# A change to a kernel

A Trainium2 kernel in Tile for eight cores. Each change is traced through the code before it is run; then its result is given, and at the end why.

## The inputs

From the reference program:

~~~python
kernel_name = 'mk_xattn_ffn_d1_seqx_r8_c86f24'
~~~

The reference program's inputs, by name, type and shape, before any split over the cores:

~~~text
x: bfloat16 [16, 128, 256]
ctx_1024: bfloat16 [16, 128, 128]
fside_BxSx2_0: bfloat16 [16, 128, 2]
L0_xattn_Wq: bfloat16 [256, 256]
L0_xattn_Wkv: bfloat16 [128, 512]
L0_xattn_Wout: bfloat16 [256, 256]
L0_xattn_bout: bfloat16 [256]
L0_ffn_gate_w: bfloat16 [256, 8]
L0_ffn_gate_b: bfloat16 [8]
L0_ffn_w1: bfloat16 [8, 256, 1024]
L0_ffn_b1: bfloat16 [8, 1024]
L0_ffn_w2: bfloat16 [8, 1024, 256]
L0_ffn_b2: bfloat16 [8, 256]
~~~

## The kernel

This version passes the check below.

~~~python
import numpy as np
import ml_dtypes
import concourse.bass as bass
import concourse.tile as tile
from concourse import mybir
BF = mybir.dt.bfloat16
F32 = mybir.dt.float32
I32 = mybir.dt.int32
I16 = mybir.dt.int16
U32 = mybir.dt.uint32
ACTF = mybir.ActivationFunctionType
ALU = mybir.AluOpType
ENG = mybir.EngineType
ALL = ("core_a", "core_b", "hbm")
T = 256
OFF = 256
BOUT = 8
def input_shard_spec():
    return {
        "x": (ALL, None, None),
        "ctx_1024": (ALL, None, None),
        "fside_BxSx2_0": (ALL, None, None),
    }
def _constants():
    p = np.arange(128)
    ident = np.eye(128)
    before = (p[:, None] < p[None, :]).astype(np.float64) - OFF * ident
    hsel = (p[:, None] // 8 == np.arange(16)[None, :]).astype(np.float64)
    headmask = ((p[:, None] % 32) // 8 == np.arange(4)[None, :]).astype(np.float64)
    cb = np.concatenate([ident, before, hsel, headmask], axis=1).astype(ml_dtypes.bfloat16)
    expand = np.zeros((16, 2, 2, 128))
    for c in range(2):
        for b in range(2):
            for d in range(128):
                pf = (d % 8) // 2
                sign = 1.0 if c == 0 or d % 2 == 1 else -1.0
                expand[c * 8 + b * 4 + pf, c, b, d] = sign
    expand = expand.reshape(16, 512).astype(ml_dtypes.bfloat16)
    turn = np.zeros((2, 2, 4, 2))
    turn[0, :, :, 0] = 1.0 / (2 * np.pi)
    turn[0, :, :, 1] = 0.01 / (2 * np.pi)
    turn[1, 0] = 0.25
    cf = np.concatenate([turn.reshape(-1), np.arange(8), [-0.5, -0.5]])
    cf = np.broadcast_to(cf, (128, cf.size)).astype(np.float32)
    cf = np.ascontiguousarray(cf).view(ml_dtypes.bfloat16)
    return np.ascontiguousarray(np.concatenate([cf, cb], axis=1)), expand
def kernel(tc, ins, outs):
    nc = tc.nc
    out = outs[0]
    cb_np, ex_np = _constants()
    cb_d = nc.inline_tensor(cb_np, name="const_bf")
    ex_d = nc.inline_tensor(ex_np, name="const_ex")
    mm = nc.tensor.matmul
    V, S, P, G = nc.vector, nc.scalar, nc.tensor, nc.gpsimd
    with (
        tc.sbuf_pool(name="sb", bufs=1) as sb,
        tc.sbuf_pool(name="wk", bufs=2) as wk,
        tc.psum_pool(name="pb", bufs=2) as pbig,
        tc.psum_pool(name="pq", bufs=2) as pq,
        tc.psum_pool(name="pm0", bufs=1) as pm0,
        tc.psum_pool(name="pm1", bufs=1) as pm1,
        tc.manual_schedule(engines={ENG.PE, ENG.Activation, ENG.DVE, ENG.Pool, ENG.SP}),
    ):
        def m0(shape, name, dtype=F32):
            return pm0.tile(shape, dtype, name=name, tag="m0")
        def big(shape, name, dtype=F32):
            return pbig.tile(shape, dtype, name=name, tag="big")
        def m1(shape, name, dtype=F32):
            return pm1.tile(shape, dtype, name=name, tag="m1")
        warm_t = sb.tile([128, 512], BF, name="warm_t")
        V.memset(warm_t[:], 0.0)
        x = sb.tile([128, 2, 256], BF, name="x")
        nc.sync.dma_start(out=x[:], in_=ins["x"].rearrange("b p d -> p b d"))
        pos = sb.tile([128, 4], BF, name="pos")
        nc.sync.dma_start(out=pos[:].rearrange("p (b q) -> p b q", b=2),
                          in_=ins["fside_BxSx2_0"].rearrange("b p d -> p b d"))
        cb = sb.tile([128, 84 + 276], BF, name="cb")
        nc.sync.dma_start(out=cb[:], in_=cb_d[:, :])
        wq = sb.tile([128, 2, 256], BF, name="wq")
        nc.sync.dma_start(out=wq[:], in_=ins["L0_xattn_Wq"].rearrange("(c p) n -> p c n", p=128))
        wkv = sb.tile([128, 512], BF, name="wkv")
        nc.sync.dma_start(out=wkv[:], in_=ins["L0_xattn_Wkv"][:, :])
        ctx = sb.tile([128, 2, 128], BF, name="ctx")
        nc.sync.dma_start(out=ctx[:], in_=ins["ctx_1024"].rearrange("b p d -> p b d"))
        ex = sb.tile([16, 2, 2, 128], BF, name="ex")
        nc.sync.dma_start(out=ex[:].rearrange("p a b d -> p (a b d)"), in_=ex_d[:, :])
        wo = sb.tile([128, 2, 256], BF, name="wo")
        nc.sync.dma_start(out=wo[:], in_=ins["L0_xattn_Wout"].rearrange("(c p) n -> p c n", p=128))
        ones = sb.tile([128, 128], BF, name="ones")
        G.memset(ones[:], 1.0)
        b1 = sb.tile([128, 128], BF, name="b1")
        G.memset(b1[:], 0.0)
        b2 = sb.tile([128, 256], BF, name="b2")
        G.memset(b2[:], 0.0)
        vaug = sb.tile([128, 2, 32, 9], BF, name="vaug")
        V.memset(vaug[:, :, :, 8:9], 1.0)
        gw = sb.tile([128, 2, 8], BF, name="gw")
        gb = sb.tile([128, 8], BF, name="gb")
        boc = sb.tile([128, 2], BF, name="boc")
        G.dma_start(out=gw[:], in_=ins["L0_ffn_gate_w"].rearrange("(c p) n -> p c n", p=128))
        G.dma_start(out=boc[:], in_=ins["L0_xattn_bout"].rearrange("(c p) -> p c", p=128))
        G.dma_start(out=gb[:], in_=ins["L0_ffn_gate_b"][:].unsqueeze(0).to_broadcast([128, 8]))
        G.dma_start(out=b2[BOUT:BOUT + 1, :], in_=ins["L0_xattn_bout"][:].unsqueeze(0))
        nc.sync.dma_start(out=b1[0:64, :], in_=ins["L0_ffn_b1"].rearrange("e (c f) -> (e c) f", f=128))
        nc.sync.dma_start(out=b2[0:8, :], in_=ins["L0_ffn_b2"][:, :])
        w1 = sb.tile([128, 8, 2, 1024], BF, name="w1")
        w2 = sb.tile([128, 8, 8, 256], BF, name="w2")
        for e in range(8):
            nc.sync.dma_start(out=w1[:, e], in_=ins["L0_ffn_w1"][e].rearrange("(c p) f -> p c f", p=128))
            nc.sync.dma_start(out=w2[:, e], in_=ins["L0_ffn_w2"][e].rearrange("(c p) d -> p c d", p=128))
        turn_m = cb[:, 0:32].bitcast(F32)
        turn_a = cb[:, 32:64].bitcast(F32)
        iota8 = cb[:, 64:80].bitcast(F32)
        mhalf = cb[:, 80:84].bitcast(F32)
        ident = cb[:, 84:212]
        before = cb[:, 212:340]
        hsel = cb[:, 340:356]
        hmask = cb[:, 356:360]
        def warm(n, alloc):
            w_p = alloc([128, 512], "w_p")
            for _ in range(n):
                mm(w_p[:], lhsT=warm_t[:, 0:128], rhs=warm_t[:], start=True, stop=True)
        junk = sb.tile([128, 4], F32, name="junk")
        S.activation(out=junk[:, 0:1], in_=warm_t[:, 0:1], func=ACTF.Sin)
        warm(6, m0)
        st = sb.tile([128, 2, 6], F32, name="st")
        mv = sb.tile([128, 2, 2], F32, name="mv")
        rstd = sb.tile([128, 2], F32, name="rstd")
        xn = sb.tile([128, 2, 256], BF, name="xn")
        for b in range(2):
            V.bn_stats(out=st[:, b], in_=x[:, b])
        for b in range(2):
            V.bn_aggr(out=mv[:, b], in_=st[:, b])
        u = sb.tile([128, 16], F32, name="u")
        ui = sb.tile([128, 16], I32, name="ui")
        V.tensor_tensor(out=u[:].rearrange("p (c q f) -> p c q f", c=2, q=4),
                        in0=pos[:].unsqueeze(1).unsqueeze(3).to_broadcast([128, 2, 4, 2]),
                        in1=turn_m.rearrange("p (c q f) -> p c q f", c=2, q=4), op=ALU.mult)
        G.tensor_scalar(out=rstd[:], in0=mv[:, :, 1], scalar1=1e-5, scalar2=None, op0=ALU.add)
        G.tensor_tensor(out=rstd[:], in0=rstd[:], in1=mhalf, op=ALU.pow)
        V.tensor_tensor(out=u[:], in0=u[:], in1=turn_a, op=ALU.add)
        V.tensor_copy(out=ui[:], in_=u[:])
        V.tensor_tensor(out=u[:], in0=u[:], in1=ui[:], op=ALU.subtract)
        V.scalar_tensor_tensor(out=u[:], in0=u[:], scalar=0.5, in1=u[:], op0=ALU.is_gt, op1=ALU.subtract)
        wqs = sb.tile([128, 2, 128, 2], BF, name="wqs")
        wks = sb.tile([128, 128, 2], BF, name="wks")
        wqv = wq[:].rearrange("p c (n t) -> p c n t", t=2)
        wkv_ = wkv[:, 0:256].rearrange("p (n t) -> p n t", t=2)
        cs = sb.tile([128, 16], BF, name="cs")
        for t in range(2):
            S.copy(out=wqs[:, :, :, t], in_=wqv[:, :, :, 1 - t])
        xT = sb.tile([128, 2, 2, 128], BF, name="xT")
        xT_p = m1([128, 4, 128], "xT_p", BF)
        for b in range(2):
            for c in range(2):
                P.transpose(xT_p[:, 2 * b + c], x[:, b, c * 128:(c + 1) * 128], ident)
        S.activation(out=cs[:], in_=u[:], func=ACTF.Sin, scale=-6.283184)
        gmid_p = m0([128, 8], "gmid_p")
        for c in range(2):
            mm(gmid_p[:], lhsT=ones[:], rhs=gw[:, c], start=c == 0, stop=c == 1)
        cm = sb.tile([128, 8], F32, name="cm")
        V.tensor_scalar(out=cm[:], in0=gmid_p[:], scalar1=1.0 / 256, scalar2=None, op0=ALU.mult)
        for t in range(2):
            G.tensor_copy(out=wks[:, :, t], in_=wkv_[:, :, 1 - t])
        hm4 = sb.tile([128, 4, 128], BF, name="hm4")
        G.tensor_copy(out=hm4[:], in_=hmask.unsqueeze(2).to_broadcast([128, 4, 128]))
        bor = sb.tile([128, 2, 128], BF, name="bor")
        G.tensor_copy(out=bor[:], in_=boc[:].unsqueeze(2).to_broadcast([128, 2, 128]))
        brow = sb.tile([128, 128], BF, name="brow")
        G.tensor_copy(out=brow[:], in_=ident[:, BOUT:BOUT + 1].to_broadcast([128, 128]))
        iota = sb.tile([128, 2 * T], I16, name="iota")
        G.iota(iota[:], pattern=[[1, 2 * T]], base=-OFF, channel_multiplier=0)
        slots = sb.tile([128, T], BF, name="slots")
        G.tensor_copy(out=slots[:], in_=iota[:, 0:T])
        wqsf = wqs[:].rearrange("p c n t -> p c (n t)")
        wksf = wks[:].rearrange("p n t -> p (n t)")
        for b in range(2):
            V.tensor_scalar(out=xn[:, b], in0=x[:, b], scalar1=mv[:, b, 0:1], scalar2=rstd[:, b:b + 1],
                            op0=ALU.subtract, op1=ALU.mult)
        gwf = sb.tile([128, 2, 8], F32, name="gwf")
        gwp = sb.tile([128, 2, 2, 8], BF, name="gwp")
        warm(2, big)
        csT_p = m0([16, 128], "csT_p", BF)
        P.transpose(csT_p[:], cs[:], ident)
        csT = sb.tile([16, 128], BF, name="csT")
        S.copy(out=csT[:], in_=csT_p[:])
        xnT = sb.tile([128, 2, 2, 128], BF, name="xnT")
        xnT_p = [pbig.tile([128, 2, 128], BF, name=f"xnT_p{b}", tag="big") for b in range(2)]
        ctxT = sb.tile([128, 2, 128], BF, name="ctxT")
        tab = sb.tile([128, 2, 2, 128], BF, name="tab")
        for c in range(2):
            P.transpose(xnT_p[0][:, c], xn[:, 0, c * 128:(c + 1) * 128], ident)
        V.tensor_copy(out=xnT[:, 0], in_=xnT_p[0][:])
        V.tensor_copy(out=xT[:].rearrange("p b c t -> p (b c t)"), in_=xT_p[:].rearrange("p a t -> p (a t)"))
        ctxT_p = m0([128, 2, 128], "ctxT_p", BF)
        for b in range(2):
            P.transpose(ctxT_p[:, b], ctx[:, b], ident)
        S.copy(out=ctxT[:], in_=ctxT_p[:])
        tab_t = pbig.tile([128, 2, 512], F32, name="tab_p", tag="big")
        tab_p = [tab_t[:, b, 0:256].rearrange("p (c t) -> p c t", c=2) for b in range(2)]
        for c in range(2):
            mm(tab_p[0][:, c], lhsT=ex[:, c, 0], rhs=csT[:], start=True, stop=True)
        S.copy(out=tab[:, :, 0], in_=tab_p[0])
        for c in range(2):
            P.transpose(xnT_p[1][:, c], xn[:, 1, c * 128:(c + 1) * 128], ident)
        V.tensor_copy(out=xnT[:, 1], in_=xnT_p[1][:])
        warm(1, m0)
        for c in range(2):
            mm(tab_p[1][:, c], lhsT=ex[:, c, 1], rhs=csT[:], start=True, stop=True)
        S.copy(out=tab[:, :, 1], in_=tab_p[1])
        S.activation(out=junk[:, 1:2], in_=warm_t[:, 0:1], func=ACTF.Exp)
        rot = [[sb.tile([128, 2, 128], BF, name=f"rot{b}{c}") for c in range(2)] for b in range(2)]
        bd = [[sb.tile([128, 4, 128], BF, name=f"bd{b}{c}") for c in range(2)] for b in range(2)]
        pt = [[sb.tile([128, 16, 128], BF, name=f"pt{b}{c}") for c in range(2)] for b in range(2)]
        sq = [[sb.tile([128, 2, 128], BF, name=f"sq{b}{c}") for c in range(2)] for b in range(2)]
        qkp = {}
        def project(b, c):
            qk_p = qkp[b, c] = pq.tile([128, 2, 2, 128], F32, name="qk_p", tag="qk")
            for s, wq_ in enumerate((wq[:], wqsf)):
                for kc in range(2):
                    mm(qk_p[:, s, 0], lhsT=wq_[:, kc, c * 128:(c + 1) * 128], rhs=xnT[:, b, kc],
                       start=kc == 0, stop=kc == 1)
            for s, wk_ in enumerate((wkv[:, 0:256], wksf)):
                mm(qk_p[:, s, 1], lhsT=wk_[:, c * 128:(c + 1) * 128], rhs=ctxT[:, b], start=True, stop=True)
        rt = {}
        def rope_mult(b, c):
            t1 = rt[b, c] = wk.tile([128, 2, 2, 128], BF, name="t1")
            V.tensor_tensor(out=t1[:], in0=qkp[b, c][:],
                            in1=tab[:, :, b].unsqueeze(2).to_broadcast([128, 2, 2, 128]), op=ALU.mult)
        def rope_add(b, c):
            t1 = rt[b, c]
            V.tensor_tensor(out=rot[b][c][:], in0=t1[:, 0], in1=t1[:, 1], op=ALU.add)
        def rope_spread(b, c):
            V.tensor_tensor(out=bd[b][c][:], in0=rot[b][c][:, 0].unsqueeze(1).to_broadcast([128, 4, 128]),
                            in1=hm4[:], op=ALU.mult)
            G.tensor_tensor(out=sq[b][c][:], in0=rot[b][c][:], in1=rot[b][c][:], op=ALU.mult)
        def scores(i):
            b, c, g2 = i // 4, i // 2 % 2, i % 2
            s_p = pbig.tile([128, 2, 512], F32, name="s_p", tag="big")
            for gg in range(2):
                g = 2 * g2 + gg
                mm(s_p[:, gg], lhsT=rot[b][c][32 * g:32 * g + 32, 1],
                   rhs=bd[b][c][32 * g:32 * g + 32].rearrange("p j t -> p (j t)"), start=True, stop=True)
            S.activation(out=pt[b][c][:, 8 * g2:8 * g2 + 8].rearrange("p h t -> p (h t)"),
                         in_=s_p[:].rearrange("p a n -> p (a n)"), func=ACTF.Exp, scale=float(1.0 / np.sqrt(8.0)))
        def value_projection(b):
            v_p = m1([128, 256], "v_p")
            mm(v_p[:], lhsT=ctxT[:, b], rhs=wkv[:, 256:512], start=True, stop=True)
            return v_p
        def value_copy(b, v_p):
            V.tensor_copy(out=vaug[:, b, :, 0:8], in_=v_p[:].rearrange("p (h d) -> p h d", d=8))
        project(0, 0)
        rope_mult(0, 0)
        rope_add(0, 0)
        project(0, 1)
        woT_p = m1([128, 2, 2, 128], "woT_p", BF)
        for c in range(2):
            for i in range(2):
                P.transpose(woT_p[:, c, i], wo[:, i, c * 128:(c + 1) * 128], ident)
        warm(5, m0)
        woT = sb.tile([128, 2, 256], BF, name="woT")
        S.copy(out=woT[:].rearrange("p c n -> p (c n)"), in_=woT_p[:].rearrange("p c i n -> p (c i n)"))
        V.tensor_tensor(out=gwf[:], in0=gw[:], in1=cm[:].unsqueeze(1).to_broadcast([128, 2, 8]), op=ALU.subtract)
        rope_spread(0, 0)
        V.tensor_copy(out=gwp[:, 0], in_=gwf[:])
        scores(0)
        rope_mult(0, 1)
        V.tensor_tensor(out=gwp[:, 1], in0=gwf[:], in1=gwp[:, 0], op=ALU.subtract)
        rope_add(0, 1)
        rope_spread(0, 1)
        scores(1)
        project(1, 0)
        v_p = value_projection(0)
        warm(1, m0)
        scores(2)
        scores(3)
        project(1, 1)
        rope_mult(1, 0)
        value_copy(0, v_p)
        rope_add(1, 0)
        rope_spread(1, 0)
        wgp = sb.tile([128, 2, 2, 8], BF, name="wgp")
        wg_p = m1([128, 2, 8], "wg_p")
        for i in range(2):
            k = 0
            for hl in range(2):
                for c in range(2):
                    mm(wg_p[:, i], lhsT=woT[:, c, i * 128:(i + 1) * 128], rhs=gwp[:, hl, c], start=k == 0, stop=k == 3)
                    k += 1
        V.tensor_copy(out=wgp[:, 0], in_=wg_p[:])
        V.tensor_tensor(out=wgp[:, 1], in0=wg_p[:], in1=wgp[:, 0], op=ALU.subtract)
        scores(4)
        rope_mult(1, 1)
        v_p = value_projection(1)
        scores(5)
        rope_add(1, 1)
        x2, ap, att, aT = [], {}, {}, {}
        xn2 = [sb.tile([128, 256], BF, name=f"xn2_{b}") for b in range(2)]
        eg = [sb.tile([128, 2, 16], BF, name=f"eg{b}") for b in range(2)]
        wt = [sb.tile([128, 2], F32, name=f"wt{b}") for b in range(2)]
        lgs = {}
        x2s = sb.tile([128, 2, 256], F32, name="x2s")
        def values(b, c, alloc=m0):
            a_p = ap[b, c] = alloc([128, 16, 9], "a_p")
            for h in range(16):
                mm(a_p[:, h], lhsT=pt[b][c][:, h], rhs=vaug[:, b, 16 * c + h], start=True, stop=True)
        def weigh_values(b, c):
            a_p = ap[b, c]
            rec = wk.tile([128, 16], F32, name="rec")
            V.reciprocal(out=rec[:], in_=a_p[:, :, 8])
            att[b, c] = wk.tile([128, 16, 8], BF, name="att")
            V.tensor_tensor(out=att[b, c][:], in0=a_p[:, :, 0:8], in1=rec[:].unsqueeze(2).to_broadcast([128, 16, 8]),
                            op=ALU.mult)
        def turned(b, c):
            aT_p = m1([128, 128], "aT_p", BF)
            P.transpose(aT_p[:], att[b, c][:].rearrange("p h d -> p (h d)"), ident)
            aT[b, c] = wk.tile([128, 128], BF, name="aT")
            V.tensor_copy(out=aT[b, c][:], in_=aT_p[:])
        def base(b):
            x2t = pq.tile([128, 264], F32, name=f"x2_{b}", tag="qk")
            x2.append(x2t[:, 0:256])
            lgs[b] = x2t[:, 256:264]
            mm(x2[b], lhsT=ident, rhs=x[:, b], start=True, stop=False, skip_group_check=True)
            mm(x2[b], lhsT=brow[:], rhs=b2[:], start=False, stop=False, skip_group_check=True)
        def gate_base(b):
            for hl in range(2):
                for c in range(2):
                    for l in (xT[:, b, c], bor[:, c]):
                        mm(lgs[b], lhsT=l, rhs=gwp[:, hl, c], start=False, stop=False, skip_group_check=True)
        def project_out(b, c):
            mm(x2[b], lhsT=aT[b, c][:], rhs=wo[:, c], start=False, stop=c == 1, skip_group_check=True)
        def gate_out(b, c):
            for hl in range(2):
                mm(lgs[b], lhsT=aT[b, c][:], rhs=wgp[:, hl, c], start=False, stop=c == 1 and hl == 1,
                   skip_group_check=True)
        tmp = {}
        def norm(b):
            st2 = wk.tile([128, 6], F32, name="st2")
            mv2 = wk.tile([128, 2], F32, name="mv2")
            rs2 = wk.tile([128, 1], F32, name="rs2")
            nm2 = wk.tile([128, 1], F32, name="nm2")
            V.bn_stats(out=st2[:], in_=x2[b])
            V.bn_aggr(out=mv2[:], in_=st2[:])
            G.tensor_scalar(out=rs2[:], in0=mv2[:, 1:2], scalar1=1e-5, scalar2=None, op0=ALU.add)
            G.tensor_tensor(out=rs2[:], in0=rs2[:], in1=mhalf[:, 0:1], op=ALU.pow)
            tmp[b] = mv2, rs2, nm2
        def gate(b):
            mv2, rs2, nm2 = tmp[b]
            lg = wk.tile([128, 8], F32, name="lg")
            V.scalar_tensor_tensor(out=lg[:], in0=lgs[b], scalar=rs2[:], in1=gb[:], op0=ALU.mult, op1=ALU.add)
            top = wk.tile([128, 8], F32, name="top")
            V.max(out=top[:], in_=lg[:])
            tix = wk.tile([128, 8], U32, name="tix")
            V.max_index(out=tix[:], in_max=top[:], in_values=lg[:])
            tmp[b] = mv2, rs2, nm2, top, tix
        def choose(b):
            tix = tmp[b][4]
            i8 = iota8.unsqueeze(1).to_broadcast([128, 2, 8])
            t2 = tix[:, 0:2].unsqueeze(2).to_broadcast([128, 2, 8])
            V.tensor_tensor(out=eg[b][:, :, 0:8], in0=i8, in1=t2, op=ALU.is_equal)
            V.tensor_tensor(out=eg[b][:, :, 8:16], in0=i8, in1=t2, op=ALU.is_gt)
        def normalise(b):
            mv2, rs2, nm2, top, _ = tmp[b]
            G.tensor_scalar(out=nm2[:], in0=mv2[:, 0:1], scalar1=-1.0, scalar2=rs2[:], op0=ALU.mult, op1=ALU.mult)
            S.activation(out=xn2[b][:], in_=x2[b], func=ACTF.Identity, scale=rs2[:], bias=nm2[:])
            S.copy(out=x2s[:, b], in_=x2[b])
        def weigh_experts(b):
            top = tmp[b][3]
            dl = wk.tile([128, 1], F32, name="dl")
            G.tensor_tensor(out=dl[:], in0=top[:, 0:1], in1=top[:, 1:2], op=ALU.subtract)
            th = wk.tile([128, 1], F32, name="th")
            S.activation(out=th[:], in_=dl[:], func=ACTF.Tanh, scale=0.5)
            G.tensor_scalar(out=wt[b][:, 0:1], in0=th[:], scalar1=0.5, scalar2=0.5, op0=ALU.mult, op1=ALU.add)
            G.tensor_scalar(out=wt[b][:, 1:2], in0=th[:], scalar1=-0.5, scalar2=0.5, op0=ALU.mult, op1=ALU.add)
        values(0, 0)
        rope_spread(1, 1)
        scores(6)
        value_copy(1, v_p)
        weigh_values(0, 0)
        base(0)
        gate_base(0)
        turned(0, 0)
        values(0, 1)
        weigh_values(0, 1)
        scores(7)
        gate_out(0, 0)
        project_out(0, 0)
        warm(1, m0)
        turned(0, 1)
        values(1, 0)
        weigh_values(1, 0)
        base(1)
        gate_base(1)
        gate_out(0, 1)
        project_out(0, 1)
        norm(0)
        S.activation(out=junk[:, 2:3], in_=warm_t[:, 0:1], func=ACTF.Gelu_apprx_tanh)
        values(1, 1, big)
        turned(1, 0)
        weigh_values(1, 1)
        gate_out(1, 0)
        project_out(1, 0)
        turned(1, 1)
        gate_out(1, 1)
        project_out(1, 1)
        gate(0)
        warm(6, big)
        norm(1)
        choose(0)
        normalise(0)
        mk0 = sb.tile([128, 16], BF, name="mk0")
        G.tensor_tensor(out=mk0[:], in0=eg[0][:, 0], in1=eg[0][:, 1], op=ALU.add)
        rk_p = m0([128, 32], "rk_p")
        mm(rk_p[:, 16:32], lhsT=ones[:], rhs=mk0[:], start=True, stop=False, skip_group_check=True)
        mm(rk_p[:, 8:16], lhsT=ones[:], rhs=mk0[:, 0:8], start=False, stop=False, skip_group_check=True)
        mm(rk_p[:, 0:8], lhsT=before, rhs=mk0[:, 0:8], start=False, stop=False, skip_group_check=True)
        gate(1)
        choose(1)
        normalise(1)
        for k in range(2):
            mm(rk_p[:, 16:32], lhsT=ones[:], rhs=eg[1][:, k], start=False, stop=False, skip_group_check=True)
            mm(rk_p[:, 8:16], lhsT=before, rhs=eg[1][:, k, 0:8], start=False, stop=k == 1, skip_group_check=True)
        for b in range(2):
            weigh_experts(b)
        warm(1, big)
        y_p = [pq.tile([128, 2, T], F32, name=f"y_p{i}", tag="qk") for i in range(2)]
        for i in range(2):
            mm(y_p[i][:].rearrange("p c t -> p (c t)"), lhsT=warm_t[:, 0:128], rhs=warm_t[:], start=True, stop=True)
        cnt = sb.tile([1, 16], I32, name="cnt")
        V.tensor_scalar(out=cnt[:], in0=rk_p[0:1, 16:32], scalar1=1.0, scalar2=None, op0=ALU.max)
        rk = sb.tile([128, 32], F32, name="rk")
        V.tensor_copy(out=rk[:], in_=rk_p[:])
        bas = sb.tile([1, 8], I32, name="bas")
        V.tensor_copy(out=bas[:], in_=rk_p[0:1, 24:32])
        n_of, b_of = {}, {}
        why = "a count of tokens lies in 1..256 and a start in 0..512 by construction"
        def load_counts(q):
            for eng, name in ((ENG.DVE, "dve"), (ENG.PE, "pe"), (ENG.Activation, "act")):
                _, vals = nc.values_load_multi_w_load_instructions(
                    cnt[0:1, 4 * q:4 * q + 4], engines=[eng], min_val=1, max_val=T,
                    skip_runtime_bounds_check_because=why)
                for i, v in enumerate(vals):
                    n_of[name, 4 * q + i] = v
            _, vals = nc.values_load_multi_w_load_instructions(
                bas[0:1, 4 * q:4 * q + 4], engines=[ENG.Activation], min_val=0, max_val=2 * T,
                skip_runtime_bounds_check_because=why)
            for i, v in enumerate(vals):
                b_of[4 * q + i] = v
        yT = [sb.tile([128, 3 * T], BF, name=f"yT{c}") for c in range(2)]
        hs, xs, sels = {}, {}, {}
        def select(e):
            n = n_of["dve", e]
            r1, r2 = V.shape_register(2 * e), V.shape_register(2 * e + 1)
            V.move_shape([r1, r2], [[(1, n)], [(1, n), (T, 2)]])
            sels[e] = wk.tile([128, 2, T], BF, name="sel", bufs=3)
            for b in range(2):
                V.tensor_scalar(out=sels[e][:, b].shape_from_register(r1), in0=slots[:].shape_from_register(r1),
                                scalar1=rk[:, 8 * b + e:8 * b + e + 1], scalar2=None, op0=ALU.is_equal)
        def gather(e):
            n = n_of["pe", e]
            r2 = V.shape_register(2 * e + 1)
            p1, p2, p3, p4 = (P.shape_register(4 * e + i) for i in range(4))
            P.move_shape([p1, p2, p3, p4], [[(1, n)], [(0, n), (1, 2)], [(1, n), (T, 2)], [(0, n)]])
            g_p = m0([128, 2, T], "g_p")
            for c in range(2):
                for b in range(2):
                    mm(g_p[:, c].shape_from_register(p1), lhsT=xn2[b][:, c * 128:(c + 1) * 128],
                       rhs=sels[e][:, b].shape_from_register(p1), start=b == 0, stop=b == 1)
            xs[e] = wk.tile([128, 2, T], BF, name="xs")
            V.tensor_copy(out=xs[e][:].shape_from_register(r2), in_=g_p[:].shape_from_register(r2))
        def first(e, half):
            p1, p2, p3, _ = (P.shape_register(4 * e + i) for i in range(4))
            a1 = S.shape_register(e)
            if half == 0:
                S.move_shape([a1], [[(1, n_of["act", e]), (T, 4)]])
                hs[e] = wk.tile([128, 8, T], BF, name="hs")
            h_p = pbig.tile([128, 4, T], F32, name="h_p", tag="big")
            for q in range(2):
                k = 8 * e + 4 * half + 2 * q
                mm(h_p[:, 2 * q:2 * q + 2].shape_from_register(p3), lhsT=b1[:],
                   rhs=ident[:, k:k + 2].unsqueeze(2).to_broadcast([128, 2, T]).shape_from_register(p2),
                   start=True, stop=False, skip_group_check=True)
            for f4 in range(4):
                fc = 4 * half + f4
                for c in range(2):
                    mm(h_p[:, f4].shape_from_register(p1), lhsT=w1[:, e, c, fc * 128:(fc + 1) * 128],
                       rhs=xs[e][:, c].shape_from_register(p1), start=False, stop=c == 1, skip_group_check=True)
            S.activation(out=hs[e][:, 4 * half:4 * half + 4].shape_from_register(a1),
                         in_=h_p[:].shape_from_register(a1), func=ACTF.Gelu_apprx_tanh)
        def second(e):
            p1, p4 = P.shape_register(4 * e), P.shape_register(4 * e + 3)
            yo = [y_p[e % 2][:, 0], y_p[e % 2][:, 1]] if e < 7 else [y_p[1][:, 0], y_p[0][:, 1]]
            for c in range(2):
                mm(yo[c].shape_from_register(p1), lhsT=b2[:, c * 128:(c + 1) * 128],
                   rhs=ident[:, e:e + 1].to_broadcast([128, T]).shape_from_register(p4),
                   start=True, stop=False, skip_group_check=True)
                for fc in range(8):
                    mm(yo[c].shape_from_register(p1), lhsT=w2[:, e, fc, c * 128:(c + 1) * 128],
                       rhs=hs[e][:, fc].shape_from_register(p1), start=False, stop=fc == 7, skip_group_check=True)
                if e == 7:
                    S.copy(out=yT[c][:, bass.ds(b_of[e], T)], in_=yo[c])
            if e < 7:
                for c in (1, 0):
                    S.copy(out=yT[c][:, bass.ds(b_of[e], T)], in_=yo[c])
        ct = sb.tile([128, 4, 2, 128], BF, name="ct")
        A = sb.tile([128, 2, 2, 2 * T], BF, name="A")
        sk = sb.tile([128, 2, 2], F32, name="sk")
        prod = sb.tile([128, 2, 2, 8], F32, name="prod")
        srk = sb.tile([128, 2, 8], F32, name="srk")
        def slot_ids():
            G.tensor_tensor(out=srk[:], in0=rk[:, 0:16].rearrange("p (b e) -> p b e", b=2),
                            in1=rk[:, 24:32].unsqueeze(1).to_broadcast([128, 2, 8]), op=ALU.add)
            for b in range(2):
                G.tensor_tensor(out=prod[:, b], in0=eg[b][:, :, 0:8],
                                in1=srk[:, b].unsqueeze(1).to_broadcast([128, 2, 8]), op=ALU.mult)
            V.reduce_sum(out=sk[:], in_=prod[:], axis=mybir.AxisListType.X)
        def weigh(b):
            for k in range(2):
                V.tensor_scalar(out=A[:, b, k], in0=iota[:], scalar1=sk[:, b, k:k + 1],
                                scalar2=wt[b][:, k:k + 1], op0=ALU.is_equal, op1=ALU.mult)
        def combine_tile(s):
            ct_p = m1([128, 2, 128], "ct_p")
            for b in range(2):
                for k in range(2):
                    mm(ct_p[:, b], lhsT=A[:, b, k, s * 128:(s + 1) * 128], rhs=ident, start=k == 0, stop=k == 1)
            V.tensor_copy(out=ct[:, s], in_=ct_p[:])
        y = [[sb.tile([128, 2, 128], BF, name=f"y{h}{c}") for c in range(2)] for h in range(2)]
        def turn_back(half, cs=(0, 1)):
            yp_t = pbig.tile([128, 2, 8, 128], BF, name="yp", tag="big")
            yp = yp_t[:, :, 0:2]
            for c in cs:
                for s in range(2):
                    P.transpose(yp[:, c, s], yT[c][:, (2 * half + s) * 128:(2 * half + s + 1) * 128], ident)
                V.tensor_copy(out=y[half][c][:], in_=yp[:, c])
        def combine(half, c):
            for b in range(2):
                for s in range(2):
                    mm(o_p[c][:, b], lhsT=ct[:, 2 * half + s, b], rhs=y[half][c][:, s],
                       start=half == 0 and b == 0 and s == 0, stop=half == 1 and s == 1, skip_group_check=True)
        load_counts(0)
        select(0)
        select(1)
        gather(0)
        for e in range(8):
            first(e, 0)
            if e == 1:
                load_counts(1)
            if e < 7:
                gather(e + 1)
            if e < 6:
                select(e + 2)
            if e == 1:
                slot_ids()
            if e in (2, 3):
                weigh(e - 2)
            if e == 6:
                combine_tile(3)
            first(e, 1)
            if e:
                second(e - 1)
            if e in (4, 5, 6):
                combine_tile(e - 4)
        second(7)
        turn_back(0)
        warm(1, m0)
        o_p = [m0([128, 2, 128], "o_p0"), m1([128, 2, 128], "o_p1")]
        o = sb.tile([128, 2, 256], BF, name="o")
        turn_back(1)
        for c in range(2):
            combine(0, c)
        for c in range(2):
            combine(1, c)
            V.tensor_tensor(out=o[:, :, c * 128:(c + 1) * 128], in0=o_p[c][:], in1=x2s[:, :, c * 128:(c + 1) * 128],
                            op=ALU.add)
        ev = [sb.tile([128, 8, 256], BF, name=f"ev{b}") for b in range(2)]
        with tc.collective(replica_groups=[list(range(8))], shared_outs=[ev[0][:], ev[1][:]], sems=2) as cc:
            for b in range(2):
                cc.remote_dma_broadcast_einops(ev[b][:], o[:, b], remote_sem=cc.sems[b], repeat="R p f -> S p R f")
            for b in range(2):
                cc.wait_inc(cc.sems[b], 16, acquire=[ev[b][:]])
        for b in range(2):
            nc.sync.dma_start(out=out.rearrange("(r b) p d -> b p r d", b=2)[b], in_=ev[b][:])
~~~

## The check

Each version is built for the chip and then run in the instruction-level simulator with its race detector on. The run must end, and the outputs must be finite and agree with the reference within bounds. A version can fail by a data race, a semaphore race, a deadlock, NaN or inf, wrong values, a read of memory that it has not written, or a refusal by the build. The simulator fills memory that was never written with NaN and refuses most reads of bytes that still belong to an earlier tile. Tile gives a tile its slot at its first write; tiles of one tag take their slots in the order in which the code first writes them, while other ready work may be reordered; a deadlock over slots is found when the kernel is built. The race detector takes semaphore waits and drains, with what follows from them, as order. Queue order serves between TensorE's matmuls and transposes, except in the row-tile case below; on another engine it does not order a compute instruction's write after an earlier compute instruction's read, whatever the distance. It also counts as data races, when nothing orders them, two engines on one PSUM bank and 32-partition quadrant, reads included; two matmuls from different row tiles of one tiling mode into one bank and quadrant; and two Pool instructions in which different Q7 cores both read or both write the same 16 partitions, the cores being counted from each operand's start partition. A wait on an engine's compute instruction covers its earlier compute instructions. Most reads of SBUF or PSUM bytes last written under another tensor's name are refused, padding included.

## Change 1, to the kernel above

~~~diff
--- before.py
+++ after.py
@@ -287,13 +287,13 @@
                 for c in range(2):
                     mm(wg_p[:, i], lhsT=woT[:, c, i * 128:(i + 1) * 128], rhs=gwp[:, hl, c], start=k == 0, stop=k == 3)
                     k += 1
-        V.tensor_copy(out=wgp[:, 0], in_=wg_p[:])
-        V.tensor_tensor(out=wgp[:, 1], in0=wg_p[:], in1=wgp[:, 0], op=ALU.subtract)
         scores(4)
         rope_mult(1, 1)
-        v_p = value_projection(1)
+        V.tensor_copy(out=wgp[:, 0], in_=wg_p[:])
         scores(5)
         rope_add(1, 1)
+        V.tensor_tensor(out=wgp[:, 1], in0=wg_p[:], in1=wgp[:, 0], op=ALU.subtract)
+        warm(1, m0)
         x2, ap, att, aT = [], {}, {}, {}
         xn2 = [sb.tile([128, 256], BF, name=f"xn2_{b}") for b in range(2)]
         eg = [sb.tile([128, 2, 16], BF, name=f"eg{b}") for b in range(2)]
@@ -374,33 +374,32 @@
             G.tensor_scalar(out=wt[b][:, 1:2], in0=th[:], scalar1=-0.5, scalar2=0.5, op0=ALU.mult, op1=ALU.add)
         values(0, 0)
         rope_spread(1, 1)
+        v_p = value_projection(1)
         scores(6)
+        weigh_values(0, 0)
+        for b in range(2):
+            base(b)
+            gate_base(b)
         value_copy(1, v_p)
-        weigh_values(0, 0)
-        base(0)
-        gate_base(0)
         turned(0, 0)
         values(0, 1)
         weigh_values(0, 1)
         scores(7)
         gate_out(0, 0)
         project_out(0, 0)
-        warm(1, m0)
         turned(0, 1)
         values(1, 0)
         weigh_values(1, 0)
-        base(1)
-        gate_base(1)
+        S.activation(out=junk[:, 2:3], in_=warm_t[:, 0:1], func=ACTF.Gelu_apprx_tanh)
+        values(1, 1, big)
         gate_out(0, 1)
         project_out(0, 1)
+        weigh_values(1, 1)
         norm(0)
-        S.activation(out=junk[:, 2:3], in_=warm_t[:, 0:1], func=ACTF.Gelu_apprx_tanh)
-        values(1, 1, big)
         turned(1, 0)
-        weigh_values(1, 1)
+        turned(1, 1)
         gate_out(1, 0)
         project_out(1, 0)
-        turned(1, 1)
         gate_out(1, 1)
         project_out(1, 1)
         gate(0)
@@ -489,7 +488,9 @@
                          in_=h_p[:].shape_from_register(a1), func=ACTF.Gelu_apprx_tanh)
         def second(e):
             p1, p4 = P.shape_register(4 * e), P.shape_register(4 * e + 3)
-            yo = [y_p[e % 2][:, 0], y_p[e % 2][:, 1]] if e < 7 else [y_p[1][:, 0], y_p[0][:, 1]]
+            yo = [y_p[e % 2][:, 0], y_p[e % 2][:, 1]] if e < 7 else [y_p[1][:, 0], m1([128, T], "y_q")[:]]
+            if e == 7:
+                mm(yo[1], lhsT=warm_t[:, 0:128], rhs=warm_t[:, 0:T], start=True, stop=True, skip_group_check=True)
             for c in range(2):
                 mm(yo[c].shape_from_register(p1), lhsT=b2[:, c * 128:(c + 1) * 128],
                    rhs=ident[:, e:e + 1].to_broadcast([128, T]).shape_from_register(p4),
@@ -525,13 +526,11 @@
                     mm(ct_p[:, b], lhsT=A[:, b, k, s * 128:(s + 1) * 128], rhs=ident, start=k == 0, stop=k == 1)
             V.tensor_copy(out=ct[:, s], in_=ct_p[:])
         y = [[sb.tile([128, 2, 128], BF, name=f"y{h}{c}") for c in range(2)] for h in range(2)]
-        def turn_back(half, cs=(0, 1)):
-            yp_t = pbig.tile([128, 2, 8, 128], BF, name="yp", tag="big")
-            yp = yp_t[:, :, 0:2]
-            for c in cs:
-                for s in range(2):
-                    P.transpose(yp[:, c, s], yT[c][:, (2 * half + s) * 128:(2 * half + s + 1) * 128], ident)
-                V.tensor_copy(out=y[half][c][:], in_=yp[:, c])
+        def turn_back(half, c, alloc):
+            yp = alloc([128, 2, 128], f"yp{half}{c}", BF)
+            for s in range(2):
+                P.transpose(yp[:, s], yT[c][:, (2 * half + s) * 128:(2 * half + s + 1) * 128], ident)
+            V.tensor_copy(out=y[half][c][:], in_=yp[:])
         def combine(half, c):
             for b in range(2):
                 for s in range(2):
@@ -561,13 +560,14 @@
             if e in (4, 5, 6):
                 combine_tile(e - 4)
         second(7)
-        turn_back(0)
-        warm(1, m0)
-        o_p = [m0([128, 2, 128], "o_p0"), m1([128, 2, 128], "o_p1")]
+        turn_back(0, 0, big)
+        turn_back(0, 1, big)
+        turn_back(1, 0, m0)
         o = sb.tile([128, 2, 256], BF, name="o")
-        turn_back(1)
-        for c in range(2):
-            combine(0, c)
+        o_p = [big([128, 2, 128], f"o_p{c}") for c in range(2)]
+        combine(0, 0)
+        turn_back(1, 1, m1)
+        combine(0, 1)
         for c in range(2):
             combine(1, c)
             V.tensor_tensor(out=o[:, :, c * 128:(c + 1) * 128], in0=o_p[c][:], in1=x2s[:, :, c * 128:(c + 1) * 128],
~~~

### Trace

1. Hunks in order.
 - (a) The two `wgp` copies move past `scores(4)` and `rope_mult(1, 1)`, the second also past `scores(5)` and `rope_add(1, 1)`. `value_projection(1)` leaves that place and `warm(1, m0)` arrives. Tags m1, m0.
 - (b) `value_projection(1)` goes after `rope_spread(1, 1)`. `base`/`gate_base` for both b are issued together (tag qk). `value_copy(1, v_p)` comes after them. One `warm(1, m0)` goes. The Gelu table touch and `values(1, 1, big)` move earlier. `turned(1, 0)` and `turned(1, 1)` become adjacent.
 - (c) `second(7)` writes half c=1 to a new m1 tile `y_q`, first filled by a full-width matmul.
 - (d) `turn_back` takes one (half, c) and an allocator.
 - (e) In the tail, yp00 and yp01 are in big, yp10 in m0, yp11 in m1, and `o_p` is two big tiles.

2. PSUM space. Tag big is `[128, 2, 512]` fp32, 4 KiB, two banks, times 2 bufs: 4 banks. Tag qk is 512 fp32, one bank, times 2: 2 banks. m0 and m1 take one bank each. The total is 8. New tiles: y_q is 1 KiB, yp 512 B, o_p 1 KiB. No slot grows.

3. Hunk (a), m1 order: xT_p, woT_p, v_p(0), wg_p, v_p(1), then the aT_p tiles. Can v_p(1) wait for ever? It needs `V.tensor_tensor(out=wgp[:, 1], in0=wg_p[:], ...)` to finish. On DVE that follows `rope_mult(1, 1)`, wgp0 and `rope_add(1, 1)`. These need `project(1, 1)` and the wg_p matmuls, all earlier on TensorE. No cycle. wg_p itself waited for `value_copy(0, v_p)`, earlier on DVE. The readers of `wgp`, apart from that subtract, are the `gate_out` calls, all later.

4. The added `warm(1, m0)` writes a tile nobody reads. The previous m0 tile is another warm tile, and values(0,0) follows on the same engine. All are full-array matmuls, for which queue order serves.

5. Name `v_p`: `value_copy(0, v_p)` is called before the rebinding, and `value_copy(1, v_p)` after `v_p = value_projection(1)`. The right tiles are read.

6. Hunk (b), tag qk. First writes: qk(0,0), (0,1), (1,0), (1,1), x2_0, x2_1. x2_0 needs qk(1,0) freed by `rope_mult(1, 0)`, and x2_1 needs qk(1,1) freed by `rope_mult(1, 1)`. Both stand earlier on DVE and depend on nothing after them. Next come y_p0 and y_p1, after the normalise reads. Both accumulators being open at once is harmless: each has its own bank.

7. Accumulation bits. `base(b)` starts with `start=True`; the Trainium skill's PSUM page says this clears the bits of the whole 2 KiB bank on the written quadrants. The bits of columns 256..263 are therefore clear, and the first `gate_base` matmul overwrites while later ones add. `base(1)` clears a different bank from x2_0. `x2.append` runs for b=0 then b=1, so the indices match.

8. TensorE/DVE interleave around `values(0, 1)`.
 - TensorE: values(0,0), v_proj(1), scores(6), base0, gate_base0, base1, gate_base1, turned(0,0), values(0,1), scores(7).
 - DVE: rope_spread(1,1), weigh(0,0), value_copy(1), aT copy(0,0), weigh(0,1).
 - turned(0,0) takes m1 after value_copy(1), which waits only for v_proj(1). values(0,1) takes m0 after weigh(0,0). No backward wait.

9. vaug for b=1: `value_copy(1, v_p)` is written before `values(1, 0)` and `values(1, 1, big)` in the code. The dependency is data, so it is waited for.

10. att, bufs=2: att(1,0) reuses att(0,0), freed by the transpose of turned(0,0). att(1,1) reuses att(0,1), freed by turned(0,1). Both transposes precede on TensorE and precede the writers' calls.

11. aT, bufs=2, with the two turns now adjacent. Is aT(1,1) written before aT(0,1) is used? Its last readers, `gate_out(0, 1)` and `project_out(0, 1)`, stand before `weigh_values(1, 1)`; aT(1,0) replaces aT(0,0), read by the calls after scores(7). The m1 slot passes from aT_p(1,0) to aT_p(1,1) after the first DVE copy, which waits only for its own transpose. Then the gate_out(1,0) to project_out(1,1) matmuls have both tiles live. Closed.

12. norm(0) on DVE follows weigh(1,1), so DVE waits for values(1,1), which precedes project_out(0,1) on TensorE. The bn_stats then waits for project_out(0,1). While DVE reads bank x2_0, TensorE writes x2_1, another bank.

13. Tag big: s_p6, s_p7, a_p(1,1), then the warm tile, as before. The row-tiled `scores` matmuls put `gg` 0 and 1 in separate banks, and slot reuse is separated by the Exp read. The moved full-array values matmul waits for the Exp of s_p6.

14. Hunk (c). The conditional calls `m1` only at e == 7. m1 before it: ct_p for tiles 0, 1, 3, 2; the last DVE copy is issued in trip e=6. The fill is `mm(yo[1], lhsT=warm_t[:, 0:128], rhs=warm_t[:, 0:T], start=True, ...)`: 256 columns, zeros, one bank. Is the tail past n read unwritten by `S.copy(... in_=yo[c])`, which reads all 256? The fill writes it under the name y_q, so it is zero. The bias matmul with `start=True` then overwrites n columns and eight w2 matmuls add. `yo[1]` is an AP of [128, 256], the same form as `y_p[0][:, 1]`, so `shape_from_register(p1)` fits.

15. yo[0] is y_p[1][:, 0]; its last reader is second(5)'s copy, tracked as a dependency. Columns past n hold earlier finite results. yT coverage: start 7 is 512 minus count 7, at least 256, so columns 0..511 are all written and the end is at most 768.

16. Hunks (d) and (e). `alloc([128, 2, 128], f"yp{half}{c}", BF)` matches (shape, name, dtype). Each transpose writes 128 contiguous bf16, even and 4-byte aligned; two fill the 256 that DVE reads. Reads stay inside the written bytes of that name.

17. Tail slots. big: h_p(7,0), h_p(7,1), yp00, yp01, o_p0, o_p1. yp00 and yp01 wait for the two Gelu reads of expert 7, already needed by second(7). o_p0 waits for the copy of yp00, o_p1 for that of yp01. yp10 takes m0 after gather(7)'s copy. yp11 takes m1 after the S copy of y_q. That copy is needed for yT[1] anyway.

18. Does `combine(0, 0)` between the transposes block? It needs y[0][0] and ct; both DVE copies precede. DVE: y00, y01, y10, y11, add0, add1. TensorE: T00, T01, T10, combine00, T11, combine01, combine10, combine11. Every wait points back. o_p is 1 KiB, inside its slot's first bank. Only half 0, b 0, s 0 has start, so b=1 overwrites on clear bits and the rest add. `o_p` is bound before `combine` runs.

19. add0 on DVE reads o_p0 while TensorE writes o_p1: separate slots, so separate banks. The transfer of `o` is untouched.

20. No fault was found. The riskiest new access is ScalarE's full-width read of y_q, closed by the fill matmul over `warm_t[:, 0:T]`. Next is the reuse of big by o_p, closed by the `V.tensor_copy(out=y[half][c][:], in_=yp[:])` copies that precede it. The forecast is a pass.

Verdict before the run: it passes the check (chance of passing: 90 in 100).

### Result

The version passed the check.

## Why change 1 passed

A near version read memory that it had not written, or went out of bounds:

~~~text
concourse.bass_interp.WorkerFailure: Worker process crashed during simulation: 1 (exit code 1), 2 (exit code 1), 3 (exit code 1), 4 (exit code 1), 5 (exit code 1), 6 (exit code 1), 7 (exit code 1), 8 (exit code 1)
Worker 1 raised RuntimeError: Attempt to read data for psum tensor y_q_1317 (id: 73) accessed memory that's potentially conflicting with
- ct_p_1259 (line 69, id: 70)
(The other workers' errors are in this exception's `raised`, and on stderr.)
~~~

From that version to this one:

~~~diff
--- before.py
+++ after.py
@@ -490,4 +490,6 @@
             p1, p4 = P.shape_register(4 * e), P.shape_register(4 * e + 3)
             yo = [y_p[e % 2][:, 0], y_p[e % 2][:, 1]] if e < 7 else [y_p[1][:, 0], m1([128, T], "y_q")[:]]
+            if e == 7:
+                mm(yo[1], lhsT=warm_t[:, 0:128], rhs=warm_t[:, 0:T], start=True, stop=True, skip_group_check=True)
             for c in range(2):
                 mm(yo[c].shape_from_register(p1), lhsT=b2[:, c * 128:(c + 1) * 128],
~~~

The riskiest spot is the new tile `m1([128, T], "y_q")` for expert 7. Its bias and `w2` matmuls go through `yo[c].shape_from_register(p1)`, so they write only the first n columns, n being the expert's count. `S.copy(out=yT[c][:, bass.ds(b_of[e], T)], in_=yo[c])` reads all 256.

The m1 slot last held a `ct_p` tile of 2 x 128 fp32, which is the same 256 columns. The near version lacks only the fill, and its message refuses a read of `y_q` that conflicts with `ct_p`. The message does not name the reading instruction, but that copy is the only instruction in the code that reads `y_q`. The deciding rule is the check's: most reads of bytes last written under another tensor's name are refused.

The added `mm(yo[1], lhsT=warm_t[:, 0:128], rhs=warm_t[:, 0:T], start=True, ...)` writes all 256 columns as zeros under `y_q`; the bias matmul with `start=True` then overwrites n of them. Earlier, `y_p[0][:, 1]` was protected by the fill of both `y_p` tiles over 512 columns.

In the near version the tail would land in `yT[1]` from column 512 on, since start plus count is 512 for expert 7, and `turn_back` reads only 0..511. Stale values there would likely not reach the output on a chip (not run).

The other slot moves hold because each new first write waits, if at all, on an instruction already issued earlier.

The trace in hindsight. The forecast was right. Step 14 decided it: it asked about the tail past n in the 256-column read and closed it with the fill under the name `y_q`. The near run confirms that this line is needed, and names `ct_p`, the tile that step 14 placed in m1 just before. The result also agrees with steps 3, 8, 17 and 18, which found no backward wait over the slots.

To carry over. When a partly written accumulator moves to another tag's PSUM slot, check that every column its full-width reader takes is first written under the new tile's name; the fill made for the old tile does not carry over.
